# A change to a kernel

A Trainium2 kernel in raw Bass. Each change is traced through the code before it is run; then its result is given, and at the end why.

## The inputs

From the reference program:

~~~python
kernel_name = 'mk_adaln_ffn_d1_seqx_r8_489a11'
~~~

The reference program's inputs, by name, type and shape:

~~~text
x: float32 [8, 128, 256]
cond_2048: float32 [8, 256]
L0_cond_ada_w: float32 [256, 1536]
L0_cond_ada_b: float32 [1536]
L0_cond_qkv_w: float32 [256, 6144]
L0_cond_qkv_b: float32 [6144]
L0_cond_out_w: float32 [2048, 256]
L0_cond_out_b: float32 [256]
L0_cond_ffn_w1: float32 [256, 1024]
L0_cond_ffn_b1: float32 [1024]
L0_cond_ffn_w2: float32 [1024, 256]
L0_cond_ffn_b2: float32 [256]
L0_ffn_W_fc: float32 [1024, 256]
L0_ffn_W_proj: float32 [256, 1024]
~~~

## The kernel

This version passes the check below. Parts that the changes do not touch are left out, as marked.

~~~python
from contextlib import ExitStack
import concourse.bass as bass
from concourse import mybir
F32 = mybir.dt.float32
F32R = mybir.dt.float32r
BF16 = mybir.dt.bfloat16
ALU = mybir.AluOpType
ACT = mybir.ActivationFunctionType
AX = mybir.AxisListType
P = 128
B = 8
D = 256
KD = D // P
H = 16
HG = 4
NG = H // HG
SQ = 4
NQ = B // SQ
TQ = SQ * P
HID = 1024
NC = HID // P
UG = NQ * HG
NU = NG * UG
# ... lines 24 to 36 left out
BQ, BK, BV, BS, BO, BY = 0, 1, 2, 3, 4, 6
def adaln_block(nc, x, cond, ada_w, ada_b, qkv_w, qkv_b, out_w, out_b, ffn_w1, ffn_b1, ffn_w2, ffn_b2,
                w_fc, w_proj, out):
    ctx = ExitStack()
    with ctx:
# ... lines 42 to 48 left out
        xfull = sb("xfull", [P, KD, TQ])
        x_hi = sb("x_hi", [P, KD, B * P], F32R)
# ... lines 51 to 101 left out
        t_w = sb("t_w", [P, NG, 2 * PIECE], BF16)
# ... lines 103 to 105 left out
        ident = sb("ident", [P, P])
# ... lines 107 to 135 left out
        p1, u2 = xfull[:, 0, :], xfull[:, 1, :]
        w1T = wqk_hi[:, :, :].rearrange("p a b -> p (a b)")
        w2T = wqk_lo[:, :, :].rearrange("p a b -> p (a b)")
        bank = [ctx.enter_context(nc.psum_tensor(f"bank{n}", [P, TQ], F32)) for n in range(8)]
# ... lines 140 to 147 left out
        zeroed, ident_set, half_set = sem("zeroed"), sem("ident_set"), sem("half_set")
        small_t, small_cp = sem("small_t"), sem("small_cp")
        ada_mm, ada_ready = sem("ada_mm"), sem("ada_ready")
        st_done, mv_done, ve_done, rstd_done, xn_done, xt_done = (
            sem(n) for n in ("st_done", "mv_done", "ve_done", "rstd_done", "xn_done", "xt_done"))
        mod_a, mod_d, xs_hi, xs_lo = sem("mod_a"), sem("mod_d"), sem("xs_hi"), sem("xs_lo")
# ... lines 154 to 159 left out
        exp_done, p_done, v_done, o_h, o_l = (sem(n) for n in ("exp_done", "p_done", "v_done", "o_h", "o_l"))
# ... lines 161 to 166 left out
        norm_done = sem("norm_done")
        t_cast, t_summed, t_scaled, t_thrd, t_cmp, t_q, t_done = (
            sem(n) for n in ("t_cast", "t_summed", "t_scaled", "t_thrd", "t_cmp", "t_q", "t_done"))
        gate_mul, gated, gt_mm, xraw_mm, xT_done = (
            sem(n) for n in ("gate_mul", "gated", "gt_mm", "xraw_mm", "xT_done"))
        f1_mm, gelu_done, h_h, h_l, f2_mm, f2_gated, x3_done = (
            sem(n) for n in ("f1_mm", "gelu_done", "h_h", "h_l", "f2_mm", "f2_gated", "x3_done"))
# ... lines 174 to 179 left out
        qkv_v = qkv_w.rearrange("(k p) (s g n) -> g s p k n", p=P, s=3, g=NG)
        out_v = out_w.rearrange("(g a p) d -> g p a d", g=NG, a=HG)
        w2_v = ffn_w2.rearrange("(n c p) d -> n p c d", n=2, p=P)
        fc_v = w_fc.rearrange("(g n p) d -> g p n d", g=NG, p=P)
        proj_v = w_proj.rearrange("(m p) (g c) -> g p m c", p=P, g=NG)
        BE = BO + 1
        PAIR_AT = {4: 0, 0: 1, 1: 2, 2: 3}
        V_AT = {3: ((4, BQ), (5, BK), (6, BE), (7, BQ)), 5: ((0, BQ), (1, BK)), 6: ((2, BQ),), 7: ((3, BK),)}
        V_LAST = {3: ((4, BQ), (5, BK)), 4: ((6, BE),), 5: ((7, BE),)}
# ... lines 189 to 191 left out
        BACK = ((BE, BK), (BE, BO))
        Y3 = (2, 3, 4, 5, 7, 2, 3, 6)
        V_FIRST = (BV, BO, BO + 1, BY)
        def v_count(G, b):
            return UG * G + (b + 1 if b >= SQ else UG + b + 1)
# ... lines 197 to 205 left out
        def cols(quad, s=None):
            return slice(quad * TQ, (quad + 1) * TQ) if s is None else slice((quad * SQ + s) * P, (quad * SQ + s + 1) * P)
# ... lines 208 to 216 left out
        def _(sp):
# ... lines 218 to 224 left out
            for src, at, n in ((qkv_b, QB, 3 * H), (out_b, OB, KD), (ffn_b1, F1B, NC), (ffn_b2, F2B, KD)):
                sp.dma_start(brow[at - NA:at - NA + n, :], src.rearrange("(n p) -> n p", p=P)).then_inc(bias_in, 16)
# ... lines 227 to 235 left out
            with sp.Fori(0, NG - 1) as G:
# ... lines 237 to 253 left out
            sp.wait_ge(wqk_l, HG * NG)
# ... lines 255 to 265 left out
        def _(pool):
            nc.gpsimd.memset(ident[:, :], 0.0).then_inc(zeroed, 1)
            nc.gpsimd.memset(neg_half[:, :], -0.5).then_inc(half_set, 1)
            pool.wait_ge(zeroed, 1)
            nc.gpsimd.affine_select(out=ident[:, :], in_=ident[:, :], compare_op=ALU.not_equal, fill=1.0,
# ... lines 271 to 302 left out
            def normalise(i, j):
                pool.wait_ge(rinv_done, i + 1)
                e = prob[:, j % 2, :, :]
                nc.gpsimd.tensor_tensor(e, e, rinv[:, j % 2, :].unsqueeze(2).broadcast_to([P, SQ, P]),
                                        ALU.mult).then_inc(norm_done, 1)
# ... lines 308 to 327 left out
            def unit(G, j, last=False):
                if j == 4 and not last:
# ... lines 330 to 338 left out
                if j == 2:
                    if last:
# ... lines 341 to 343 left out
                if last:
# ... lines 345 to 382 left out
            with pool.Fori(0, NG - 1) as G:
# ... lines 384 to 389 left out
            for j in range(2, UG):
                unit(NG - 1, j, last=True)
# ... lines 392 to 396 left out
        def _(act):
# ... lines 398 to 408 left out
            def modulate(e, shift, scale, src):
                quad, xf = e % NQ, xfull if e else xq0
                if e:
                    act.wait_ge(xt_done, e)
                act.wait_ge(ada_ready, 1 if e < NQ else 2)
                if e >= 1:
                    act.wait_ge(xs_lo, KD * e)
                for s in range(SQ):
                    b = quad * SQ + s
                    if e == 0:
                        act.wait_ge(xt0_done, s // 2 + 1)
                        src = bank[6:8] if s > 1 else (bank[BV], bank[BO])
                    m = nc.scalar.activation(xf[:, 0, s * P:(s + 1) * P], src[0][:, s * P:(s + 1) * P], ACT.Identity,
# ... lines 422 to 424 left out
                hi_part(x_hi[:, 0, cols(quad)], xf[:, 0, :], xs_hi)
                if e:
                    act.wait_ge(mod_d, e + 1)
                    hi_part(x_hi[:, 1, cols(quad)], xfull[:, 1, :], xs_hi)
# ... lines 429 to 432 left out
            def keep_v(b, count, src=BV):
                act.wait_ge(v_mm, count)
                act.nop(nofuse=True)
                nc.scalar.activation(vals[:, b, :], bank[src][:, :], ACT.Copy).then_inc(v_done, 1)
# ... lines 437 to 440 left out
            def keep_k0(a, count):
                scaled_k(kT[:, :], bank[BK][:, :], (HG * (NG - 1) if a == HG - 1 else 0) + a, k_mm, count, k0_done)
            def keep_q1(a, G, count):
                act.wait_ge(q_mm, count)
                nc.scalar.activation(q1T[:, a, :], bank[BQ][:, :], ACT.Identity,
# ... lines 446 to 448 left out
            def copy_p1(G, a):
                act.wait_ge(p1_mm, pair(G, a))
                act.nop(nofuse=True)
                nc.scalar.activation(p1, bank[BQ][:, :], ACT.Copy).then_inc(p1_cp, 1)
            def copy_u2(G, a):
                act.wait_ge(p6_mm, pair(G, a))
                act.nop(nofuse=True)
                nc.scalar.activation(u2, bank[BQ][:, :], ACT.Copy).then_inc(u2_cp, 1)
            def copy_u3(G, a):
                scaled_k(u3[:, :], bank[BQ][:, :], HG * G + a, p7_mm, pair(G, a), u3_cp)
            def pair_k0(G, a):
                scaled_k(kT[:, :], bank[BQ][:, :], HG * G + a, p4_mm, pair(G, a), k0_done)
# ... lines 461 to 465 left out
            def exps(i, j, seqs):
                for s in seqs:
                    e = nc.scalar.activation(prob[:, j % 2, s, :], bank[BS][:, s * P:(s + 1) * P], ACT.Exp,
                                             bias=negmax[:, j % 2, s:s + 1],
                                             accum_out=rowsum[:, j % 2, s:s + 1])
                if SQ - 1 in seqs:
                    e.then_inc(exp_done, 1)
            def o_hi_part(G, j):
                biased_hi(head_output(j)[0][:, :], bank[BO][:, :], HG * G + VB + j % HG, pv_mm, UG * G + j + 1, o_h)
            def before(G, j):
                return (G, j - 1) if j else (G - 1, UG - 1)
            def copy_xT(quad, src):
                act.wait_ge(xraw_mm, quad + 1)
                for c in range(KD):
                    m = nc.scalar.activation(xT[:, c, cols(quad)], src[c][:, :], ACT.Copy)
                m.then_inc(xT_done, 1)
            def w1_hi_part(n):
                act.wait_ge(w1_in, 16)
                hi_part(w1_hi[:, n * TQ:(n + 1) * TQ], raw_w1[:, n * TQ:(n + 1) * TQ], w1_h)
            def w2_hi_part(n):
                act.wait_ge(w2_in, 16 * (n // 2 + 1))
                hi_part(w2_hi[:, n * TQ:(n + 1) * TQ], raw_w2[:, n % 2 * TQ:(n % 2 + 1) * TQ], w2_h)
            def cast_ternary(loaded):
                act.wait_ge(tern_in, loaded)
                nc.scalar.activation(t_bf[:, :], t_raw[:, :, :].rearrange("p a b -> p (a b)"), ACT.Copy).then_inc(t_cast, 1)
            def keep_p(i):
                act.wait_ge(t_mm, i + 1)
                nc.scalar.activation(probT[:, :, :].rearrange("p s t -> p (s t)"), bank[BV][:, :], ACT.Copy).then_inc(p_done, 1)
            def unit(G, j, last=False):
                i = UG * G + j
                pair_unit = j in PAIR_AT and not last
                if last and j >= UG - 2:
                    keep_p(i - 1)
                if j == 4 and not last:
                    for k in range(KD):
                        wkeep_v(k, 16 * G + 32)
                if pair_unit:
                    copy_p1(*pair_head(G, j))
                act.wait_ge(max_done, i + 1)
# ... lines 505 to 510 stand in the diff
                    w2_hi_part(0)
                    w2_hi_part(1)
# ... lines 513 to 519 stand in the diff
                    keep_k1(HG - 1, NG - 1, 8)
                    w2_hi_part(2)
                o_hi_part(*before(G, j))
                if not last:
                    if j in (5, 6, 7):
                        wqk_hi_part(WS_AT[j], 32 * G + 64)
                    if j in WS_AT:
                        ws_hi_part(G + 1, WS_AT[j])
                for b, src in vs[2:]:
                    keep_v(b, v_count(G, b), src)
                if pair_unit:
                    pair_k0(*pair_head(G, j))
                if j == 1:
                    wo_hi_part(0, 16 * G + 16)
                    cast_ternary(32 * G + 32)
                if j == 2:
                    wo_hi_part(1, 16 * G + 16)
                    if not last:
                        wqk_hi_part(0, 32 * G + 64)
                if last:
                    for n in W1_AT.get(j, ()):
                        w1_hi_part(n)
            act.dma_start(crow, cond).then_inc(cond_in, 16)
            act.dma_start(arow, ada_b.rearrange("(n p) -> n p", p=P)).then_inc(arow_in, 16)
            act.wait_ge(small_t, 1)
# ... lines 545 to 555 stand in the diff
            act.wait_ge(small_cp, 4)
            wqk_hi_part(1, 32)
            keep_k0(0, 1)
            wqk_hi_part(2, 32)
            keep_v(0, 1)
            act.wait_ge(max_done, 1)
            exps(0, 0, range(SQ))
            keep_k0(1, 2)
            wqk_hi_part(3, 32)
            modulate(1, SHIFT1, SCALE1, bank[6:8])
            for b in range(1, SQ):
                keep_v(b, b + 1, V_FIRST[b])
            act.wait_ge(max_done, 2)
            exps(1, 1, range(SQ))
            for n in range(2):
                act.wait_ge(xc_raw, 3 + n)
                hi_part(xc_hi[:, 2 * n:2 * n + 2, :], xc[:, 2 * n:2 * n + 2, :], xc_h)
            ws_hi_part(0, 3)
            o_hi_part(0, 0)
            keep_k0(2, 5)
            wo_hi_part(0, 16)
            cast_ternary(32)
            with act.Fori(0, NG - 1) as G:
                for g, j in group_units(G, range(2, UG + 2)):
                    unit(g, j)
            for j in range(2, UG):
                unit(NG - 1, j, last=True)
            modulate(2, SHIFT2, SCALE2, bank[0:2])
# ... lines 584 to 590 stand in the diff
                if n >= 2:
                    act.wait_ge(h_l, n - 1)
                nc.scalar.activation(hbuf[:, n % 2, :], bank[n % 2][:, :], ACT.Gelu,
                                     bias=bias[:, F1B + c:F1B + c + 1]).then_inc(gelu_done, 1)
                act.wait_ge(gelu_done, n + 1)
                hi_part(hid_hi[:, c, :], hbuf[:, n % 2, :], h_h)
            def x3_hi(quad):
                for k in range(KD):
                    act.wait_ge(x3_done, KD * quad + k + 1)
                    hi_part(x_hi[:, k, cols(quad)], xfull[:, k, :], xs_hi)
# ... lines 601 to 607 stand in the diff
            act.wait_ge(half_set, 1)
# ... lines 609 to 616 stand in the diff
                n = NC * quad + c
                act.wait_ge(z_mm, n + 1)
                if n >= 2:
                    act.wait_ge(r_done, n - 1)
                nc.scalar.activation(relu[:, n % 2, :], bank[n % 2][:, :], ACT.Relu).then_inc(relu_done, 1)
            def square_root(quad):
                q = slice(quad * SQ, (quad + 1) * SQ)
                act.wait_ge(sum_mm, quad + 1)
                act.wait_ge(eps_set, 1)
                nc.scalar.activation(root[:, q], bank[(BY, 0)[quad]][:, 0:2 * SQ].rearrange("p (s x) -> p s x", x=2)[:, :, 0],
                                     ACT.Sqrt, scale=1.0 / HID, bias=rms_eps[:, :]).then_inc(root_done, 1)
            def square_relu(quad, c):
                n = NC * quad + c
                act.wait_ge(relu_done, n + 1)
                act.wait_ge(r_l, n - 1)
                act.wait_ge(sq_done, n - 1)
                nc.scalar.activation(hbuf[:, n % 2, :], relu[:, n % 2, :], ACT.Square).then_inc(r_done, 1)
            def ternary_hidden(quad, c, between=None):
                n = NC * quad + c
                act.wait_ge(r_done, n + 1)
                hi_part(hidden(quad, c)[0], hbuf[:, n % 2, :], r_h)
                if between:
                    between()
                if c:
                    if c > 2 or quad:
                        act.wait_ge(sq_sum, (NC - 1) * quad + max(c - 2, 0))
                    dst = h2[:, c % 2, :]
                else:
                    dst = h2_sum[:, quad, :]
                nc.scalar.activation(dst, hbuf[:, n % 2, :], ACT.Square).then_inc(sq_done, 1)
            relu_of(0, 0)
            for c in range(NC):
                if c + 1 < NC:
                    relu_of(0, c + 1)
                ternary_hidden(0, c, between=(lambda: x3_hi(1)) if c == NC - 1 else None)
# ... lines 652 to 667 left out
        def _(dve):
            nc.vector.memset(yT[:, :, :], 0.0).then_inc(y_acc, 1)
            dve.wait_ge(ident_set, 1)
            nc.vector.tensor_copy(ident_bf[:, :], ident[:, :]).then_inc(ident_set, 1)
# ... lines 672 to 714 left out
            def modulate(e, shift, scale, src):
                quad, xf = e % NQ, xfull if e else xq0
                if e:
                    dve.wait_ge(xt_done, e)
                dve.wait_ge(ada_ready, 1 if e < NQ else 2)
                if e:
                    dve.wait_ge(xs_lo, KD * e)
                for s in range(SQ):
                    b = quad * SQ + s
                    if e == 0:
                        dve.wait_ge(xt0_done, s // 2 + 1)
                        src = bank[6:8] if s > 1 else (bank[BV], bank[BO])
                    m = nc.vector.tensor_scalar(xf[:, 1, s * P:(s + 1) * P], src[1][:, s * P:(s + 1) * P],
# ... lines 728 to 730 left out
                if e:
                    split_lo(quad, KD * e)
                else:
                    nc.vector.tensor_copy(x_hi[:, 1, cols(quad)], xf[:, 1, :]).then_inc(x01_hi, 1)
                    dve.wait_ge(x01_hi, 1)
                    x_lo_part(quad, 1, xf)
                    dve.wait_ge(xs_hi, 1)
                    x_lo_part(quad, 0, xf)
            def x_lo_part(quad, k, xf=xfull):
                nc.vector.tensor_tensor(x_lo[:, k, cols(quad)], xf[:, k, :], x_hi[:, k, cols(quad)].bitcast(F32),
                                        ALU.subtract).then_inc(xs_lo, 1)
            def split_lo(quad, count):
                for k in range(KD):
                    dve.wait_ge(xs_hi, count + k)
                    x_lo_part(quad, k)
# ... lines 746 to 751 left out
            def biased(dst, src, at, done):
                nc.vector.tensor_scalar(dst, src, bias[:, at:at + 1], None, ALU.add).then_inc(done, 1)
            def keep_q0(a, G, count):
                dve.wait_ge(q_mm, count)
                biased(qT[:, :], bank[BQ][:, :], HG * G + QB + a, q0_done)
# ... lines 757 to 762 left out
            def joined(dst, src, at, part, done):
                nc.vector.scalar_tensor_tensor(out=dst, in0=src, scalar=bias[:, bass.ds(at, 1)], in1=part,
                                               op0=ALU.add, op1=ALU.add).then_inc(done, 1)
            def pair_q0(G, a):
                dve.wait_ge(p1_cp, pair(G, a))
                dve.wait_ge(p2_mm, pair(G, a))
                joined(qT[:, :], bank[BK][:, :], HG * G + QB + a, p1, q0_done)
            def pair_k1(G, a):
                dve.wait_ge(u3_cp, pair(G, a))
                dve.wait_ge(p5_mm, pair(G, a))
                nc.vector.scalar_tensor_tensor(out=k1T[:, a, :], in0=bank[BE][:, :], scalar=SCALE, in1=u3[:, :],
                                               op0=ALU.mult, op1=ALU.add).then_inc(k1_done, 1)
            def pair_q1(G, a):
                dve.wait_ge(p3_mm, pair(G, a))
                joined(q1T[:, a, :], bank[BE][:, :], HG * G + QB + a, u2, q1_done)
            def x_sums():
                raw = xc
                nc.vector.tensor_tensor(raw[:, 0, :], xfull[:, 0, :], xq0[:, 0, :], ALU.subtract).then_inc(xc_raw, 1)
                nc.vector.tensor_tensor(raw[:, 2, :], xfull[:, 1, :], xfull[:, 0, :], ALU.subtract).then_inc(xc_raw, 1)
                dve.wait_ge(xc_raw, 1)
                nc.vector.tensor_tensor(raw[:, 1, :], xfull[:, 1, :], raw[:, 0, :], ALU.subtract).then_inc(xc_raw, 1)
# ... lines 784 to 791 left out
            def o_lo_part(G, j):
                hi, lo = head_output(j)
                dve.wait_ge(o_h, UG * G + j + 1)
                nc.vector.scalar_tensor_tensor(out=lo[:, :], in0=bank[BO][:, :], scalar=bias[:, bass.ds(HG * G + VB + j % HG, 1)],
                                               in1=hi[:, :].bitcast(F32), op0=ALU.add, op1=ALU.subtract).then_inc(o_l, 1)
            def before(G, j, n):
                return (G, j - n) if j >= n else (G - 1, UG + j - n)
            def gate_y(quad):
                dve.wait_ge(y_acc, NQ * NG + quad)
                for c in range(KD):
                    y = yT[:, c, cols(quad)].rearrange("p (s t) -> p s t", s=SQ)
                    nc.vector.tensor_tensor(y, y, seq_scale(GATE1 + c, quad), ALU.mult).then_inc(gate_mul, 1)
                dve.wait_ge(xT_done, quad + 1)
                for c in range(KD):
                    dve.wait_ge(gate_mul, KD * quad + c + 1)
                    m = nc.vector.tensor_tensor(yT[:, c, cols(quad)], yT[:, c, cols(quad)], xT[:, c, cols(quad)], ALU.add)
                m.then_inc(gated, 1)
            def accumulate(i, G, quad, last=False):
                dve.wait_ge(out_mm, i + 1)
                dve.wait_ge(y_acc, NQ * G + quad + 1)
                for c in range(KD):
                    y = yT[:, c, cols(quad)]
                    if last:
# ... lines 815 to 837 left out
            def unit(G, j, last=False):
                i = UG * G + j
                first, second = (isinstance(i, int) and i == n for n in range(2))
                pair_unit = j in PAIR_AT and not last and not first and not second
                end = last and j >= UG - 2
                if not first and not second:
                    o_lo_part(*before(G, j, 2))
                dve.wait_ge(s_mm, i + 1)
                nc.vector.tensor_reduce(negmax[:, j % 2, :], bank[BS][:, :].rearrange("p (s t) -> p s t", s=SQ),
                                        axis=AX.X, op=ALU.max, negate=True).then_inc(max_done, 1)
                if not first and not end:
                    keep_p(i - 1)
                if last and j == 3:
                    ternary_compare(G, 1)
                if first:
                    normalise(1)
                if pair_unit:
                    pair_q0(*pair_head(G, j))
                if last and j == UG - 1:
                    normalise(2)
                dve.wait_ge(exp_done, i + 1)
                nc.vector.reciprocal(rinv[:, j % 2, :], rowsum[:, j % 2, :]).then_inc(rinv_done, 1)
                if pair_unit:
                    pair_k1(*pair_head(G, j))
                if first:
                    keep_q0(1, 0, 2)
                if last and j == 2:
                    keep_q0(HG - 1, NG - 1, 7)
                if last and j == UG - 2:
                    dve.wait_ge(gt_mm, 1)
                    stats_of(2)
                if j == 5:
                    accumulate(i - 2, G, 0, last)
                if last and j == 5:
                    gate_y(0)
                if j == 1 and not second:
                    accumulate(i - 2, G - 1, 1)
                if j == (2 if last else 3):
# ... lines 876 to 881 stand in the diff
                    pair_q1(*pair_head(G, j))
            stats_half(0)
            stats_half(1)
            normalise_half(0)
            dve.wait_ge(small_cp, 2)
            scales = bias[:, SCALE1:SCALE1 + NA].rearrange("p (a c) -> p a c", a=2)[:, :, 0:KD]
            nc.vector.tensor_scalar(scales, scales, 1.0, None, ALU.add).then_inc(scale_bias, 1)
            normalise_half(1)
            def ada_part(n, c0, c1, src):
                dve.wait_ge(scale_bias, 1)
                dve.wait_ge(ada_mm, 1 + SQ * n)
                nc.vector.tensor_tensor(ada[:, c0:c1, :], src[:, c0 * B:c1 * B].rearrange("p (c b) -> p c b", b=B),
                                        bias[:, c0:c1].unsqueeze(2).broadcast_to([P, c1 - c0, B]), ALU.add).then_inc(ada_ready, 1)
            ada_part(0, 0, GATE1, bank[5])
            modulate(0, SHIFT1, SCALE1, bank[0:2])
            dve.wait_ge(small_cp, 4)
            keep_q0(0, 0, 1)
            dve.wait_ge(x1_in, 16)
            stats_of(1)
            unit(0, 0)
            modulate(1, SHIFT1, SCALE1, bank[6:8])
            unit(0, 1)
            keep_qk1(0, 0, 3, BQ, BK)
            x_sums()
            keep_qk1(1, 0, 4, BE, BY)
            x_sums_lo(0)
            keep_q0(2, 0, 5)
            x_sums_lo(1)
            ada_part(1, GATE1, NA, bank[7])
            keep_qk1(2, 0, 6, BE, BY)
            with dve.Fori(0, NG - 1) as G:
                for g, j in group_units(G, range(2, UG + 2)):
                    unit(g, j)
            for j in range(2, UG):
                unit(NG - 1, j, last=True)
            o_lo_part(NG - 1, UG - 2)
            modulate(2, SHIFT2, SCALE2, bank[0:2])
            def h_lo_part(quad, c):
                n = NC * quad + c
                plain_lo(hid_lo[:, c, :], hbuf[:, n % 2, :], hid_hi[:, c, :], h_h, n + 1, h_l)
            def x3_steps(quad):
                def gate(c):
                    def step():
                        if c == 0:
                            dve.wait_ge(f2_mm, quad + 1)
                            dve.wait_ge(xs_lo, KD * (4 + quad))
                        nc.vector.scalar_tensor_tensor(
                            out=xfull[:, c, :].rearrange("p (s t) -> p s t", s=SQ), in0=bank[BY + c][:, :].rearrange("p (s t) -> p s t", s=SQ),
                            scalar=bias[:, F2B + c:F2B + c + 1], in1=seq_scale(GATE2 + c, quad),
                            op0=ALU.add, op1=ALU.mult).then_inc(f2_gated, 1)
                    return step
                def residual(c):
                    def step():
                        dve.wait_ge(f2_gated, KD * quad + c + 1)
                        dve.wait_ge(gated, quad + 1)
                        nc.vector.tensor_tensor(xfull[:, c, :], xfull[:, c, :], yT[:, c, cols(quad)], ALU.add).then_inc(x3_done, 1)
                    return step
                return gate(0), gate(1), residual(0), residual(1)
            def copy_wT(n):
                dve.wait_ge(wt_mm, n + 1)
# ... lines 942 to 950 stand in the diff
                if c == 5:
                    dve.wait_ge(gt_mm, 2)
                    stats_of(3)
            normalise(3)
            copy_wT(0)
            copy_wT(1)
            modulate(3, SHIFT2, SCALE2, bank[BO:BO + 2])
# ... lines 958 to 974 stand in the diff
                dve.wait_ge(relu_done, n + 1)
                if n >= 2:
                    dve.wait_ge(sq_done, n - 1)
                    dve.wait_ge(r_l, n - 1)
                else:
                    dve.wait_ge(h_l, 2 * NC - 1 + n)
                if quad and c - 1 in ON_SCALAR:
                    dve.wait_ge(r_done, n)
                nc.vector.tensor_tensor(hbuf[:, n % 2, :], r, r, ALU.mult).then_inc(r_done, 1)
            def ternary_r_lo(quad, c):
                n = NC * quad + c
                hi, lo = hidden(quad, c)
                plain_lo(lo, hbuf[:, n % 2, :], hi, r_h, n + 1, r_l)
            def row_scale(quad):
                q = slice(quad * SQ, (quad + 1) * SQ)
                dve.wait_ge(root_done, quad + 1)
                nc.vector.reciprocal(rms[:, q], root[:, q]).then_inc(rms_done, 1)
            def finish(b):
                dve.wait_ge(y3_mm, b + 1)
                dve.wait_ge(rms_done, b // SQ + 1)
                nc.vector.scalar_tensor_tensor(out=xr[:, b, :], in0=bank[Y3[b]][:, 0:D], scalar=rms[:, b:b + 1],
                                               in1=xt[:, b, :], op0=ALU.mult, op1=ALU.add).then_inc(fin, 1)
            def add_squares(quad, c):
                dve.wait_ge(sq_done, NC * quad + c + 1)
                if c > 1:
                    dve.wait_ge(sq_sum, (NC - 1) * quad + c - 1)
                nc.vector.tensor_tensor(h2_sum[:, quad, :], h2_sum[:, quad, :], h2[:, c % 2, :], ALU.add).then_inc(sq_sum, 1)
            gate0, gate1, residual0, residual1 = x3_steps(1)
            for c in range(NC):
                ternary_r(0, c)
                if c == NC - 1:
                    residual0()
                    residual1()
                if c == NC - 2:
                    gate0()
                if c:
                    ternary_r_lo(0, c - 1)
                if c == NC - 2:
                    gate1()
# ... lines 1014 to 1016 left out
            split_lo(1, KD * 5)
# ... lines 1018 to 1038 left out
        def _(pe):
# ... lines 1040 to 1045 left out
            def project(dst, qk, a, quad):
                return split_mm(dst[:, :], [(wqk_hi[:, qk * KD + k, a * P:(a + 1) * P], wqk_lo[:, qk * KD + k, a * P:(a + 1) * P],
                                             x_hi[:, k, cols(quad)], x_lo[:, k, cols(quad)]) for k in range(KD)])
            def qk_products(a, G, quad, banks=(BQ, BK), between=None):
# ... lines 1050 to 1055 left out
            def product(dst, w, n, a, x, c, start=False):
# ... lines 1057 to 1060 left out
                else:
                    bh, bl = x_hi[:, c[0], cols(c[1])], x_lo[:, c[0], cols(c[1])]
                return split_mm(bank[dst][:, :], [(wh[:, n, s], wl[:, n, s], bh, bl)], start=start)
            def pair_p1(G, a):
                pe.wait_ge(wqk_l, head(G, a) + 1)
                product(BQ, "raw", 0, a, "raw", (0, 0), start=True).then_inc(p1_mm, 1)
            def pair_p2(G, a):
                product(BK, "raw", 1, a, "raw", (1, 0), start=True).then_inc(p2_mm, 1)
            def pair_p6(G, a):
# ... lines 1070 to 1072 left out
                product(BQ, "sum", 1, a, "sum", 1).then_inc(p6_mm, 1)
            def pair_p5(G, a):
                pe.wait_ge(q1_done, head(G, a))
                pe.wait_ge(k1_done, head(G, a))
                product(BE, "sum", 0, a, "sum", 0, start=True).then_inc(p5_mm, 1)
            def pair_p7(G, a):
                pe.wait_ge(u2_cp, pair(G, a))
                product(BQ, "sum", 2, a, "sum", 2).then_inc(p7_mm, 1)
            def pair_p4(G, a):
                pe.wait_ge(u3_cp, pair(G, a))
                product(BQ, "raw", 3, a, "sum", 3).then_inc(p4_mm, 1)
            def pair_p3(G, a):
                pe.wait_ge(k1_done, head(G, a) + 1)
                product(BE, "sum", 3, a, "raw", (1, 1)).then_inc(p3_mm, 1)
            def v_block(G, b, dst=BV):
                pe.wait_ge(wv_l, KD * G + KD)
                split_mm(bank[dst][:, :], [(x_hi[:, k, b * P:(b + 1) * P], x_lo[:, k, b * P:(b + 1) * P],
                                           wv_hi[:, k, :], wv_lo[:, k, :]) for k in range(KD)]).then_inc(v_mm, 1)
            def scores(G, j):
# ... lines 1092 to 1097 left out
                for s in range(SQ):
                    t = slice(s * P, (s + 1) * P)
                    m = nc.tensor.matmul(bank[BS][:, t], q[:, t], k[:, t], start=True, stop=True)
                m.then_inc(s_mm, 1)
            def transpose_p(i, j):
                pe.wait_ge(norm_done, i + 1)
                for s in range(SQ):
                    m = nc.tensor.transpose(bank[BV][:, s * P:(s + 1) * P], prob[:, j % 2, s, :], ident[:, :])
                m.then_inc(t_mm, 1)
            def pv(G, j):
                a, quad = j % HG, j // HG
                pe.wait_ge(p_done, UG * G + j + 1)
                if isinstance(G, int) and UG * G + j == NU - 2:
                    pe.wait_ge(o_l, NU - 2)
                pe.wait_ge(v_done, UG * G + SQ * (quad + 1))
                for s in range(SQ):
                    b, h = quad * SQ + s, slice(a * P, (a + 1) * P)
                    m = nc.tensor.matmul(bank[BO][:, s * P:(s + 1) * P], vals[:, b, h], probT[:, s, :], start=True, stop=True)
                m.then_inc(pv_mm, 1)
            def out_half(G, j, c):
                a, quad = j % HG, j // HG
                if c == 0:
                    pe.wait_ge(o_l, UG * G + j + 1)
# ... lines 1121 to 1131 left out
            def before(G, j, n):
                return (G, j - n) if j >= n else (G - 1, UG + j - n)
            def pair_unit(G, j):
                i, (g, a) = UG * G + j, pair_head(G, j)
                scores(G, j)
                if j == 4:
                    pe.wait_ge(v_done, v_count(G, 7))
                if j == 0:
                    pe.wait_ge(v_done, v_count(G - 1, 3))
# ... lines 1141 to 1144 left out
                pv(*before(G, j, 1))
                pair_p7(g, a)
                pair_p5(g, a)
                out_half(*before(G, j, 2), 0)
                pair_p4(g, a)
                out_half(*before(G, j, 2), 1)
                pair_p3(g, a)
            def value_unit(G, j):
# ... lines 1153 to 1157 left out
                if j == 5:
                    pe.wait_ge(q0_done, head(G + 1, 0) + 1)
                    pe.wait_ge(k0_done, head(G + 1, 0) + 1)
                if j > 5:
                    pe.wait_ge(v_done, v_count(G, j - 6))
                first, *others = V_AT[j]
                v_block(VG, *first)
                if others:
                    v_block(VG, *others.pop(0))
                out_product(*before(G, j, 2))
                pv(*before(G, j, 1))
                for b, dst in others:
                    if b == 7:
                        pe.wait_ge(v_done, v_count(G, 4))
                    v_block(VG, b, dst)
            def unit(G, j):
                if j in PAIR_AT:
                    pair_unit(G, j)
                else:
                    value_unit(G, j)
            def last_unit(j, extra=None):
                G, i = NG - 1, UG * (NG - 1) + j
                scores(G, j)
                transpose_p(i - 1, (j - 1) % 2)
                if j == 2:
                    qk_products(HG - 1, G, 0)
                if j == 3:
                    v_block(G, 4, BQ)
                    v_block(G, 5, BK)
                if j == 4:
                    pe.wait_ge(q1_done, head(G, 2) + 1)
                    v_block(G, 6, BE)
                if j == 5:
                    pe.wait_ge(v_done, v_count(G, 6))
                    v_block(G, 7, BE)
# ... lines 1193 to 1200 stand in the diff
                    transpose_raw(1, (bank[BE], bank[BS]))
                    transpose_p(i, j % 2)
            def transpose_raw(quad, dst):
                for s in range(SQ):
                    if quad:
                        pe.wait_ge(x1_in, 16)
                    else:
                        pe.wait_ge(x0_in[s // 2], 16)
                    for k in range(KD):
                        m = nc.tensor.transpose(dst[k][:, s * P:(s + 1) * P], xt[:, quad * SQ + s, k * P:(k + 1) * P], ident[:, :])
# ... lines 1211 to 1219 stand in the diff
            m.then_inc(small_t, 1)
            pe.wait_ge(arow_in, 16)
            nc.tensor.transpose(bank[6][:, 0:NA], arow, ident[0:NA, 0:NA]).then_inc(small_t, 1)
            def ada_product(c0, c1, w, dst):
                at = 0 if w is ada_w1 else GATE1
                for c in range(c0, c1):
                    for k in range(KD):
                        m = nc.tensor.matmul(dst[:, c * B:(c + 1) * B], w[:, k, (c - at) * P:(c - at + 1) * P],
                                             condT[:, k, :], start=k == 0, stop=k == KD - 1)
                m.then_inc(ada_mm, 1)
            def transpose_x(e, dst):
                src = xn2 if e >= NQ else xn1 if e else xn
                if e == 0:
                    for s in range(SQ):
                        if s < SQ - 1:
                            pe.wait_ge(xn0_done, s + 1)
                        else:
                            pe.wait_ge(xn_done, 1)
                        dst = bank[6:8] if s > 1 else (bank[BV], bank[BO])
                        for k in range(KD):
                            m = nc.tensor.transpose(dst[k][:, s * P:(s + 1) * P], src[:, s, k * P:(k + 1) * P], ident[:, :])
                        if s % 2:
                            m.then_inc(xt0_done, 1)
                    return
                pe.wait_ge(xn_done, e + 1)
                for k in range(KD):
# ... lines 1246 to 1260 stand in the diff
                    nc.tensor.matmul(bank[BQ][:, :], wqk_hi[:, k, 0:P], x_hi[:, k, cols(0)], start=k == 1, stop=False)
                pe.wait_ge(wqk_l, 1)
                for k in (1, 0):
                    nc.tensor.matmul(bank[BQ][:, :], wqk_lo[:, k, 0:P], x_hi[:, k, cols(0)], start=False, stop=False)
                for n, k in enumerate((1, 0)):
                    pe.wait_ge(xs_lo, n + 1)
                    m = nc.tensor.matmul(bank[BQ][:, :], wqk_hi[:, k, 0:P], x_lo[:, k, cols(0)], start=False, stop=k == 0)
                m.then_inc(q_mm, 1)
            def first_values():
                for k in range(KD):
                    pe.wait_ge(wv_h, k + 1)
                    for part in (x_hi, x_lo):
                        nc.tensor.matmul(bank[BV][:, :], part[:, k, 0:P], wv_hi[:, k, :], start=k == 0 and part is x_hi, stop=False)
                for k in range(KD):
                    pe.wait_ge(wv_l, k + 1)
                    m = nc.tensor.matmul(bank[BV][:, :], x_hi[:, k, 0:P], wv_lo[:, k, :], start=False, stop=k == KD - 1)
                m.then_inc(v_mm, 1)
            first_query()
            pe.wait_ge(bias_in, 64)
            nc.tensor.transpose(bank[4][:, 0:NBIAS - NA], brow, ident[0:NBIAS - NA, 0:NBIAS - NA]).then_inc(small_t, 1)
# ... lines 1281 to 1286 stand in the diff
            v_block(0, 1, V_FIRST[1])
            v_block(0, 2, V_FIRST[2])
            pe.wait_ge(mod_a, 2)
            pe.wait_ge(mod_d, 2)
            pe.wait_ge(ada2_in, 16)
            ada_product(GATE1, GATE1 + 2, ada_w2, bank[7])
            v_block(0, 3, V_FIRST[3])
            ada_product(GATE1 + 2, GATE1 + 4, ada_w2, bank[7])
            scores(0, 1)
            transpose_p(0, 0)
            pe.wait_ge(xs_lo, 2 * KD)
            qk_products(0, 0, 1)
            pv(0, 0)
            qk_products(1, 0, 1, (BE, BY))
            ada_product(GATE1 + 4, GATE1 + 6, ada_w2, bank[7])
            pe.wait_ge(q1_done, 1)
            pe.wait_ge(k1_done, 1)
            qk_products(2, 0, 0)
            ada_product(GATE1 + 6, GATE1 + 8, ada_w2, bank[7])
            pe.wait_ge(q1_done, 2)
            pe.wait_ge(k1_done, 2)
            qk_products(2, 0, 1, (BE, BY))
            pe.wait_ge(ada_ready, 2)
            with pe.Fori(0, NG - 1) as G:
                for g, j in group_units(G, range(2, UG + 2)):
                    unit(g, j)
            def transpose_y(quad):
                pe.wait_ge(gated, quad + 1)
                for s in range(SQ):
                    for c in range(KD):
                        m = nc.tensor.transpose(bank[BACK[quad][s // 2]][:, (s % 2) * D + c * P:(s % 2) * D + (c + 1) * P],
                                                yT[:, c, cols(quad, s)], ident[:, :])
                m.then_inc(gt_mm, 1)
            def transpose_y0():
                pe.wait_ge(v_done, UG * NG)
# ... lines 1322 to 1324 left out
            out_product(NG - 1, UG - 2)
            def ffn1(quad, c):
# ... lines 1327 to 1329 left out
                split_mm(bank[n % 2][:, :],
                         [(w1_hi[:, k * HID + c * P:k * HID + (c + 1) * P], w1_lo[:, k * HID + c * P:k * HID + (c + 1) * P],
                           x_hi[:, k, cols(quad)], x_lo[:, k, cols(quad)]) for k in range(KD)]).then_inc(f1_mm, 1)
# ... lines 1333 to 1358 left out
            def first_ffn1():
                for k in range(KD):
                    pe.wait_ge(xs_hi, 2 * KD + k)
                    for part in (w1_hi, w1_lo):
                        nc.tensor.matmul(bank[0][:, :], part[:, k * HID:k * HID + P], x_hi[:, k, cols(0)],
                                         start=k == 0 and part is w1_hi, stop=False)
                for k in range(KD):
                    pe.wait_ge(xs_lo, 2 * KD + k + 1)
                    m = nc.tensor.matmul(bank[0][:, :], w1_hi[:, k * HID:k * HID + P], x_lo[:, k, cols(0)],
# ... lines 1368 to 1370 left out
            for c in range(NC):
                if c:
                    ffn1(0, c)
                else:
                    first_ffn1()
                    pv(NG - 1, UG - 1)
                if c == 2:
                    out_product(NG - 1, UG - 1)
                if c == 5:
                    pe.wait_ge(xT_done, 2)
                    transpose_y(1)
                if c == 6:
                    pe.wait_ge(t_done, NG)
# ... lines 1384 to 1387 left out
            pe.wait_ge(y_acc, NQ * NG + 1)
# ... lines 1389 to 1400 left out
            def ternary1(quad, c):
# ... lines 1402 to 1404 left out
                for k in range(KD):
                    w = w1T[:, k * HID + c * P:k * HID + (c + 1) * P]
                    for part in (x_hi, x_lo):
                        m = nc.tensor.matmul(bank[n % 2][:, :], w, part[:, k, cols(quad)],
                                             start=k == 0 and part is x_hi, stop=k == KD - 1 and part is x_lo)
# ... lines 1410 to 1426 left out
            pe.wait_ge(x3_done, KD)
# ... lines 1428 to 1481 left out
~~~

## The check

Each version is built for the chip and then run in the instruction-level simulator with its race detector on. The run must end, and the outputs must be finite and agree with the reference within bounds. A version can fail by a data race, a semaphore race, a deadlock, NaN or inf, wrong values, a read of memory that it has not written, or a refusal by the build. The simulator fills memory that was never written with NaN and refuses most reads of bytes that still belong to an earlier tile.

## Change 1, to the kernel above

~~~diff
--- before.py
+++ after.py
@@ -505,6 +505,8 @@
                 exps(i, j, range(2))
                 if pair_unit:
                     copy_u2(*pair_head(G, j))
+                if last and j == 5:
+                    keep_v(7, v_count(G, 7), BE)
                 exps(i, j, range(2, SQ))
                 if last and j == 2:
                     keep_k0(HG - 1, 7)
@@ -513,7 +515,7 @@
                 if pair_unit:
                     copy_u3(*pair_head(G, j))
                 vs = (V_LAST if last else V_AT).get(j, ())
-                for b, src in vs[:2]:
+                for b, src in vs[:0 if last and j == 5 else 2]:
                     keep_v(b, v_count(G, b), src)
                 if last and j == 6:
                     keep_q1(HG - 1, NG - 1, 8)
@@ -545,11 +547,11 @@
             nc.scalar.activation(condT[:, :, :], bank[7][:, 0:KD * B].rearrange("p (k b) -> p k b", k=KD), ACT.Copy).then_inc(small_cp, 1)
             act.wait_ge(small_t, 2)
             nc.scalar.activation(bias[:, 0:NA], bank[6][:, 0:NA], ACT.Copy).then_inc(small_cp, 1)
-            copy_xT(0, (bank[BQ], bank[BK]))
             wqk_hi_part(0, 32, wqk0_in)
             modulate(0, SHIFT1, SCALE1, bank[0:2])
             for k in range(KD):
                 wkeep_v(k, 16)
+            copy_xT(0, (bank[BE], bank[BS]))
             act.wait_ge(small_t, 3)
             nc.scalar.activation(bias[:, NA:NBIAS], bank[4][:, 0:NBIAS - NA], ACT.Copy).then_inc(small_cp, 1)
             nc.scalar.activation(kbias[:, :], bank[4][:, KB - NA:VB - NA], ACT.Copy, scale=SCALE).then_inc(small_cp, 1)
@@ -584,7 +586,7 @@
             keep_p(NU - 1)
             act.wait_ge(half_set, 1)
             nc.scalar.activation(scratch[:, :], neg_half[:, :], ACT.Gelu)
-            w2_hi_part(3)
+            o_hi_part(NG - 1, UG - 1)
             def ffn1_gelu(quad, c):
                 n = NC * quad + c
                 act.wait_ge(f1_mm, n + 1)
@@ -601,7 +603,7 @@
             for c in range(NC):
                 ffn1_gelu(0, c)
                 if c == 0:
-                    o_hi_part(NG - 1, UG - 1)
+                    w2_hi_part(3)
                 if c == 1:
                     copy_xT(1, (bank[BE], bank[BS]))
             modulate(3, SHIFT2, SCALE2, bank[BO:BO + 2])
@@ -609,8 +611,6 @@
             nc.scalar.activation(ones[:, :], neg_half[:, 0:2], ACT.Copy, scale=-2.0).then_inc(ones_set, 1)
             for c in range(NC):
                 ffn1_gelu(1, c)
-                if c == 3:
-                    x3_hi(0)
             act.wait_ge(half_set, 1)
             nc.scalar.activation(scratch[:, :], neg_half[:, :], ACT.Sqrt, scale=-2.0)
             def relu_of(quad, c):
@@ -876,6 +876,8 @@
                     ternary_scale(G, free=last)
                 if j == 3 and not last:
                     ternary_compare(G, 1)
+                if last and j == 3:
+                    dve.wait_ge(norm_done, i + 1)
                 if j == (3 if last else 4):
                     ternary_compare(G, -1)
                 if pair_unit:
@@ -942,9 +944,9 @@
                 nc.vector.tensor_copy((w1T, w2T)[n // 2][:, n % 2 * HID:(n % 2 + 1) * HID],
                                       bank[2 + n][:, :].bitcast(BF16)).then_inc((w1T_done, w2T_done)[n // 2], 1)
             for c in range(NC):
-                h_lo_part(0, c)
                 if c == 0:
                     o_lo_part(NG - 1, UG - 1)
+                h_lo_part(0, c)
                 if c == 1:
                     accumulate(NU - 1, NG - 1, 1, last=True)
                     gate_y(1)
@@ -958,17 +960,16 @@
             copy_wT(2)
             copy_wT(3)
             gate0, gate1, residual0, residual1 = x3_steps(0)
+            for step in (gate0, gate1, residual0, residual1):
+                step()
             for c in range(NC):
                 h_lo_part(1, c)
-                if c == 0:
-                    gate0()
-                    gate1()
-                if c == 1:
-                    residual0()
-                if c == 2:
-                    residual1()
-                if c == 4:
-                    split_lo(0, KD * 4)
+                if c < KD:
+                    dve.wait_ge(x3_done, c + 1)
+                    nc.vector.tensor_copy(x_hi[:, c, cols(0)], xfull[:, c, :]).then_inc(xs_hi, 1)
+                elif c < 2 * KD:
+                    dve.wait_ge(xs_hi, KD * 4 + c - KD)
+                    x_lo_part(0, c - KD)
             def ternary_r(quad, c):
                 n = NC * quad + c
                 r = relu[:, n % 2, :]
@@ -1193,8 +1194,12 @@
                 if j == UG - 2:
                     pe.wait_ge(v_done, v_count(G, 5))
                     qk_products(HG - 1, G, 1, (BQ, BV), between=extra)
+                if j == UG - 2:
+                    pe.wait_ge(o_l, UG * G + j - 1)
+                    pv(*before(G, j, 1))
                 out_product(*before(G, j, 2))
-                pv(*before(G, j, 1))
+                if j != UG - 2:
+                    pv(*before(G, j, 1))
                 if j == UG - 1:
                     transpose_x(2, bank[0:2])
                     pe.wait_ge(exp_done, NU)
@@ -1211,9 +1216,9 @@
                 m.then_inc(xraw_mm, 1)
             def keep_awake(n):
                 for _ in range(n):
-                    nc.tensor.transpose(bank[BS][:, 0:P], ident[:, :], ident[:, :])
+                    nc.tensor.matmul(bank[BQ][:, 0:P], ident[:, :], ident[:, :], start=True, stop=True)
             pe.wait_ge(ident_set, 1)
-            keep_awake(9)
+            keep_awake(5)
             pe.wait_ge(cond_in, 16)
             for k in range(KD):
                 m = nc.tensor.transpose(bank[7][:, k * B:(k + 1) * B], crow[:, k * P:(k + 1) * P], ident[0:B, 0:B])
@@ -1246,15 +1251,15 @@
                     for s in range(SQ):
                         m = nc.tensor.transpose(dst[k][:, s * P:(s + 1) * P], src[:, s, k * P:(k + 1) * P], ident[:, :])
                 m.then_inc(xt_done, 1)
-            transpose_raw(0, (bank[BQ], bank[BK]))
-            keep_awake(4)
+            keep_awake(7)
             pe.wait_ge(small_cp, 2)
             pe.wait_ge(ada1_in, 16)
             ada_product(0, GATE1, ada_w1, bank[5])
             transpose_x(0, bank[0:2])
-            keep_awake(13)
+            pe.wait_ge(ada_ready, 1)
+            transpose_raw(0, (bank[BE], bank[BS]))
+            keep_awake(3)
             def first_query():
-                pe.wait_ge(xT_done, 1)
                 pe.wait_ge(wqk_h, 1)
                 for k, ready in ((1, x01_hi), (0, xs_hi)):
                     pe.wait_ge(ready, 1)
@@ -1281,6 +1286,7 @@
             project(bank[BK], 1, 0, 0).then_inc(k_mm, 1)
             first_values()
             pe.wait_ge(small_cp, 4)
+            pe.wait_ge(xT_done, 1)
             scores(0, 0)
             qk_products(1, 0, 0)
             transpose_x(1, bank[6:8])
~~~

### Trace

**1. Diff by hunk.**
- ACT last unit 5: `keep_v(7, …, BE)` moves between the two `exps`. Bank 5, v_mm, v_done.
- ACT start: `copy_xT(0)` moves after `wkeep_v`, and its sources become banks 5 and 3.
- ACT tail: `o_hi_part(NG-1, UG-1)` goes before the gelu loop, and `w2_hi_part(3)` goes to c == 0.
- ACT: `x3_hi(0)` is removed.
- DVE last unit 3: new wait norm_done i+1.
- DVE: `o_lo_part` goes before `h_lo_part(0,0)`. The x3 steps of quad 0 go before the loop. The x_hi copy and xs_hi increments are now on DVE.
- PE last unit 6: new wait on o_l, and `pv` goes before `out_product`.
- PE start: `keep_awake` becomes a matmul into bank 0. `transpose_raw(0)` is later and in banks 5 and 3. The xT_done wait moves to just before `scores(0,0)`.

**2. Early keep_v(7).** G=3, so v_count(3,7)=32. PE last unit 5 issues scores(29) and transpose_p(28), waits v_done 31, then runs `v_block(G, 7, BE)`. The 31 comes from ACT's keep_v(6) in unit 4. Transpose 28 needs norm_done 29, hence exp_done 29, also from unit 4. Nothing asks for exp_done 30, so the middle wait is met. V_LAST[5] has one entry; `vs[:0]` drops it and `vs[2:]` is empty, so v_done rises once, to 32. Bank 5 is next written by the y transpose, behind `pe.wait_ge(v_done, UG * NG)`. The second exps still reads bank 3 and negmax slot 1. No fault.

**3. Start, PE side.** The order is keep_awake(5), crow and arow transposes, keep_awake(7), ada_product into bank 5, transpose_x(0) into banks 2, 4, 6, 7. Then comes `pe.wait_ge(ada_ready, 1)` and transpose_raw into 5 and 3. Does DVE still read bank 5? `ada_part(0, 0, GATE1, bank[5])` increments ada_ready on its completion, so that read is over. Bank 3 has no earlier reader. ada_part needs ada_mm 1 and scale_bias, both available before the new wait, so no cycle forms. Bank 0 receives only PE writes until first_query, whose first matmul has `start=k == 1`, true for the first k. ident is an SBUF fp32 operand behind ident_set; output [128,128] fits one bank.

**4. Start, ACT side.** modulate(0) waits ada_ready 1 and xt0_done, both issued before transpose_raw or independent of it. Then wkeep_v runs, and copy_xT waits xraw_mm 1. PE waits xT_done only before `scores(0, 0)`, the first new writer of bank 3. The first new writer of bank 5 is `v_block(0, 2, …)`, later still. Between them first_query needs x01_hi, xs_hi, wqk_l, and first_values needs wv_h; the printed ACT steps that feed them stand before copy_xT. The brow transpose goes to bank 4, whose modulate readers finished before x01_hi and xs_hi rose. small_t 3 is awaited after copy_xT, which does not need it. The removed xT_done wait before first_query protected banks 0 and 1 only, no longer sources. The start closes.

**5. PE last unit 6.** G=3, j=6: the wait is o_l ≥ 24+5=29, so unit 4's low part has left bank BO before pv(5) overwrites it. DVE supplies 29 at the head of its unit 6, after o_h 29, from ACT unit 5 on pv_mm 29, which PE issued in unit 5. pv(5) waits p_done 30, from ACT's keep_p(29) at the head of unit 6, itself on t_mm 30, already issued. v_done 32 is from step 2. The new waits therefore resolve.

**6. What did the old order protect?** Previously pv_mm 30 implied out_product(4) had finished; now only out_product(3). ACT's o_hi_part(5) writes `head_output(5)[0]` after pv_mm 30 while out_product(4) reads `head_output(4)`. Is that one buffer? The definition is left out. In `pair_unit`, pv(j-1) precedes out_half(j-2), so the loop already lets part j-1 be written beside reads of part j-2, and `head_output` takes only j. Alternating slots fit: 5 replaces 3, whose product PE finished before pv(5). probT is rewritten by keep_p(30) after t_mm 31, behind pv(5). pv(6) then waits `o_l, NU - 2`=30.

**7. ACT tail.** o_hi_part(31) waits pv_mm 32. PE issues pv(31) after first_ffn1, needing xs_hi 4, 5 and xs_lo 5, 6 from modulate(2), plus p_done 32 from `keep_p(NU - 1)` just above. No gelu is required by either. out_product(30) waited o_l 31, so bank BO was free. w2 parts stay in order 0..3, so w2_h counts match; consumers of w2_h 4 are left out, but ffn2 comes only after the first gelu.

**8. x3 quad 0 on DVE.** gate0 waits f2_mm 1 now with h_l=8 rather than 9. Could f2(0) depend on h_lo_part(1,0)? Its inputs are quad 0's, complete at h_l 8. The PE order there is left out. But gelu(1,0) overwrites hid_hi[:,0] with only f1_mm 9 and h_l 7 as waits in print, and even if some ffn1(1,·) came first, gelus 8 and 9 need only h_l 7 and 8. That closes as far as the print goes.

**9. xs_hi counts.** modulate(0) gives 1, since its k=1 uses x01_hi. The later calls give 3, 5, 7. DVE copies make 8 and 9, and DVE waits `KD * 4 + c - KD`: c=2 gives 8, c=3 gives 9. Can two engines' increments mix? DVE's split_lo in modulate(3) waited for 7 before its own. ACT's next ones, in x3_hi(1), follow x3_done 3, reached long after DVE waited for 9. So each value has one source. xs_lo becomes 9, 10, as split_lo(1, 10) and gate0(1) with 10 expect.

**10. Data of that copy.** Each copy waits x3_done c+1, satisfying the same-engine read-after-write warning. x_hi cols(0) was last read by ffn1(0,·), complete because f2_mm is 1 and PE matmuls complete in order. Output dtype F32R matches DVE's earlier `x01_hi` copy form; SBUF to SBUF is legal. xfull was last read by modulate(3), finished by xs_hi 7 and xs_lo 8.

**11. norm_done wait.** i=27, so norm_done 28. rinv_done 28 is raised earlier in the same DVE unit, and pool's normalise waits that alone. Pool's unit body is left out; whether it first waits for the compare that follows on DVE cannot be read. transpose_p(27) needs 28 anyway, and compare(G, 1) and the scale have been issued. No printed cycle.

**12. Weighing.** No printed line yields a fault. The riskiest new access is pv(5) over bank BO, closed by `pe.wait_ge(o_l, UG * G + j - 1)`. Next is transpose_raw into bank 5, closed by the ada_ready wait. Residual doubt sits in pool's unit (a hang) and `head_output`'s slots. The forecast is a pass.

Verdict before the run: it passes the check (chance of passing: 81 in 100).

### Result

The version passed the check. It also gave the right result on a Trainium2 chip.

## Why change 1 passed

A near version failed with a data race:

~~~text
PsumBankConflict: PSUM bank conflict (core 0): Activation READ(bank3) and the earlier PE WRITE(bank3) both use PSUM bank 3, partitions 0-31, and nothing orders them: the earlier instruction is PE instruction #42 and engine Activation is only synchronized with PE instructions through #39.
Prior Instruction I-1847 :  PE Matmult out=[dt.float32@bank3_set:[[512, 128], [1, 128]]] in=[dt.float32@ident_set:[[128, 128], [1, 128]], dt.float32@ident_set:[[128, 128], [1, 128]]] start_tensor_calc=True stop_tensor_calc=True tile_size=(128, 128) tile_position=(0, 0) 
[cut]
~~~

From that version to this one:

~~~diff
--- before.py
+++ after.py
@@ -1217,5 +1217,5 @@
             def keep_awake(n):
                 for _ in range(n):
-                    nc.tensor.matmul(bank[BS][:, 0:P], ident[:, :], ident[:, :], start=True, stop=True)
+                    nc.tensor.matmul(bank[BQ][:, 0:P], ident[:, :], ident[:, :], start=True, stop=True)
             pe.wait_ge(ident_set, 1)
             keep_awake(5)
~~~

The weakest place is the start. PE now runs `transpose_raw(0, (bank[BE], bank[BS]))` and then `keep_awake(3)`, while Activation's `copy_xT(0, (bank[BE], bank[BS]))` waits only for `xraw_mm` 1, the last raw transpose. The three later warm-up matmuls carry no semaphore that this copy waits on. They are harmless because they write `bank[BQ]`, bank 0: no printed instruction reads it before `first_query` overwrites it with `start=k == 1`. The first new write of bank 3, `scores(0, 0)`, stands behind `pe.wait_ge(xT_done, 1)`.

The near version differs in one line, `bank[BS]` in `keep_awake`. Its message names a 128-column PE Matmult of ident by ident into bank 3 and an Activation read of bank 3. PE #42 against sync through #39 leaves three matmuls, very likely `keep_awake(3)`, with #39 the incrementing transpose; the reader is very likely the second copy of `copy_xT`.

The rule, in the message and in the Trainium skill's page "PSUM — Partial Sum Buffer", is that two engines' accesses to one bank and quadrant must be ordered. The earlier kernel also warmed up in bank 3, but its raw transposes and `copy_xT` used banks 0 and 1. The near version on a chip: not run.

The trace in hindsight. The forecast was right. Step 3 decided the start with "Bank 0 receives only PE writes until first_query", and step 4 put the xT_done wait before `scores(0, 0)`. Step 3's list leaves out `keep_awake(3)` after the raw transposes, so the near danger was never named.

Step 9 is false in "xs_lo becomes 9, 10, as split_lo(1, 10)": `split_lo` waits on xs_hi, for 10 and 11. Of the two, only gate0 of quad 1 waits for xs_lo 10.

Step 6 inferred the `head_output` slots, and steps 7, 8 and 11 met left-out w2_h consumers, PE order and pool code. The pass settles these doubts for the simulator; the chip run gave the right result.

To carry over. When PSUM scratch writes such as warm-up matmuls follow a producer's semaphore increment, check that their bank is not one that another engine reads after waiting on that increment alone, above all when a change moves the producer to new banks.
